# Double-buffering the prologue's row-maximum products across two PSUM tensors and moving constant setup off the start of a raw Bass graph-attention kernel

A Trainium2 kernel in raw Bass, reviewed for correctness before it was run.

## The reference

~~~python
import numpy as np
import jax
import jax.numpy as jnp
def _softmax(x, axis=-1):
    return jax.nn.softmax(x, axis=axis)
def _gelu(x):
    return jax.nn.gelu(x, approximate=True)
def _silu(x):
    return jax.nn.silu(x)
def _sigmoid(x):
    return jax.nn.sigmoid(x)
def _layernorm(x, axis=-1, eps=1e-05):
    m = jnp.mean(x, axis=axis, keepdims=True)
    v = jnp.var(x, axis=axis, keepdims=True)
    return (x - m) / jnp.sqrt(v + eps)
def _scatter_add(tgt, idx, src, axis=0):
    return tgt.at[idx].add(src)
def _segment_sum(src, seg, n):
    return jax.ops.segment_sum(src, seg, n)
kernel_name = 'mk_adj_resnorm_d1_adj_r2_19387d'
def setup_inputs(seed: int=0):
    np.random.seed(seed)
    _w = jnp.asarray
    def _rec_inputs():
        import jax
        import jax.numpy as jnp
        _gk = jax.random.key(seed)
        x = -0.0001071 + 1.001 * jax.random.normal(jax.random.fold_in(_gk, 1), (8, 1500, 64), jnp.float32)
        _a = jax.random.bernoulli(jax.random.fold_in(_gk, 2), 0.00533333, (8, 1500, 1500))
        _af = _a.astype(jnp.float32)
        adj = _af
        return (x, adj)
    x, adj = _rec_inputs()
    def _L0_gnn_setup():
        import jax, jax.numpy as jnp
        import numpy as np
        B, N, F = (2, 1500, 64)
        H, OUT, ATT = (4, 16, 16)
        DENSITY = 0.01
        key = jax.random.key(seed)
        ks = jax.random.split(key, 6)
        h = jax.random.normal(ks[0], (B, N, F), dtype=jnp.float32)
        a = (jax.random.uniform(ks[1], (B, N, N)) < DENSITY).astype(jnp.float32)
        glorot = lambda k, shape: jax.random.uniform(k, shape, jnp.float32, -1.0, 1.0) * jnp.sqrt(6.0 / (shape[-2] + shape[-1]))
        kernel = glorot(ks[2], (H, F, OUT))
        attention_kernel = glorot(ks[3], (H, F, ATT))
        attention_kernel_2 = glorot(ks[4], (H, F, ATT))
        bias = jax.random.normal(ks[5], (1, 1, H, OUT), dtype=jnp.float32) * 0.01
        return {'h': h, 'a': a, 'kernel': kernel, 'attention_kernel': attention_kernel, 'attention_kernel_2': attention_kernel_2, 'bias': bias}
    _L0_gnn_all = _L0_gnn_setup()
    _L0_gnn_in = {k: v for k, v in _L0_gnn_all.items() if k in ('kernel', 'attention_kernel', 'attention_kernel_2', 'bias')}
    del _L0_gnn_all
    return {'x': x, 'adj': adj, 'L0_gnn_kernel': _L0_gnn_in['kernel'], 'L0_gnn_attention_kernel': _L0_gnn_in['attention_kernel'], 'L0_gnn_attention_kernel_2': _L0_gnn_in['attention_kernel_2'], 'L0_gnn_bias': _L0_gnn_in['bias']}
def reference(x, adj, L0_gnn_kernel, L0_gnn_attention_kernel, L0_gnn_attention_kernel_2, L0_gnn_bias):
    import jax
    import jax.numpy as jnp
    def _L0_gnn_ref(h, a, kernel, attention_kernel, attention_kernel_2, bias):
        import jax, jax.numpy as jnp
        import numpy as np
        B, N, F = (2, 1500, 64)
        H, OUT, ATT = (4, 16, 16)
        DENSITY = 0.01
        feats = jnp.einsum('bnf,hfo->bhno', h, kernel)
        f_self = jnp.einsum('bnf,hfd->hbnd', h, attention_kernel)
        f_other = jnp.einsum('bnf,hfd->hbdn', h, attention_kernel_2)
        a_h = a[None]
        scores = jnp.einsum('hbnd,hbdm->hbnm', f_self, f_other)
        masked = a_h * scores
        masked = jnp.where(masked >= 0, masked, 0.2 * masked)
        masked = masked / jnp.sqrt(jnp.float32(ATT))
        masked = masked + jnp.where(a_h == 0, jnp.float32(-1000000000.0), jnp.float32(0.0))
        attn = jax.nn.softmax(masked, axis=-1)
        attn = attn * jnp.where(a_h == 0, jnp.float32(0.0), jnp.float32(1.0))
        attn = jnp.transpose(attn, (1, 0, 2, 3))
        node_features = jnp.einsum('bhnm,bhmo->bhno', attn, feats)
        node_features = node_features + jnp.transpose(bias, (0, 2, 1, 3))
        node_features = jax.nn.relu(node_features)
        node_features = jnp.transpose(node_features, (0, 2, 1, 3))
        return node_features.reshape(-1, N, H * OUT)
    x = _layernorm(x + _L0_gnn_ref(x, adj, L0_gnn_kernel, L0_gnn_attention_kernel, L0_gnn_attention_kernel_2, L0_gnn_bias), axis=-1)
    return x
_drawn_inputs = setup_inputs
def setup_inputs(seed=0):
    import zlib
    import numpy as np
    out = dict(_drawn_inputs(seed))
    spreads = {}
    factors = {'L0_gnn_bias': 7.684}
    for name, (base, spread) in spreads.items():
        noise = np.random.default_rng([zlib.crc32(name.encode()), seed]).standard_normal(out[name].shape)
        drawn = base * np.exp(spread * noise) if base else spread * noise
        out[name] = jnp.asarray(drawn.astype(out[name].dtype))
    for name, factor in factors.items():
        out[name] = (out[name] * factor).astype(out[name].dtype)
    return out
~~~

## The kernel before

This version passed the check below.

~~~python
import concourse.bass as bass
from concourse import mybir
from contextlib import ExitStack
def graph_attention_resnorm(nc: bass.Bass, x: bass.AP, adj: bass.AP, w_value: bass.AP, w_self: bass.AP,
                            w_other: bass.AP, bias: bass.AP, out: bass.AP):
    F32, BF16 = mybir.dt.float32, mybir.dt.bfloat16
    ALU, ACT = mybir.AluOpType, mybir.ActivationFunctionType
    GRAPHS, N, F = x.shape
    HEADS, _, D = w_value.shape
    TILE = 125
    TILES = N // TILE
    CT = 4
    CHUNK = CT * TILE
    CPG = TILES // CT
    CHUNKS = GRAPHS * CPG
    HALF = CHUNK // 2
    STEPS = TILES * 2
    PARTS = 6 * D
    ROWS = PARTS + 3 * HEADS
    MASKED = 1e30
    LOWEST = -1e12
    LOW, HIGH = -400.0, 160.0
    SLOPE, SCALE, EPS = 0.2, D ** -0.5, 1e-5
    EXPS, COLDS = 8, 2
    SHARE = 4
    LAG = 6
    LOOPED = 2 * CPG
    CUT = 16
    TURNS = CHUNKS // LOOPED - 1
    ctx = ExitStack()
    with ctx:
        def sb(name, shape, dt=F32):
            return ctx.enter_context(nc.sbuf_tensor(name, shape, dt))
        def sem(name):
            return ctx.enter_context(nc.semaphore(name))
        eye = sb("eye", [128, 128])
        eye_pair = sb("eye_pair", [TILE, 2, TILE], BF16)
        w_scores = sb("w_scores", [2 * F, 2, HEADS, D])
        w_values = sb("w_values", [2 * F, HEADS, D])
        bias_row = sb("bias_row", [TILE, F])
        own_head = sb("own_head", [128, HEADS], BF16)
        minus_half = sb("minus_half", [TILE, CT])
        adj_in = sb("adj_in", [TILE, CT, N])
        x_in = sb("x_in", [TILE, TILES, F])
        residual = sb("residual", [TILE, CT, F])
        mask = sb("mask", [TILE, CPG, CT, N], BF16)
        q_stack = sb("q_stack", [ROWS, 2, HEADS, N], BF16)
        k_stack = sb("k_stack", [ROWS, 2, HEADS, N], BF16)
        values = sb("values", [TILE, 2, TILES, HEADS, 32])
        x_t = sb("x_t", [2 * F, TILES // 2, TILE])
        part1 = sb("part1", [128, N], BF16)
        part2 = sb("part2", [128, N], BF16)
        part3 = sb("part3", [128, N], BF16)
        rest = sb("rest", [128, N])
        masked_out = sb("masked_out", [TILE, N], BF16)
        top = sb("top", [TILE, 2, CT, HEADS])
        clipped = sb("clipped", [TILE, CT, HEADS])
        minus_shift = sb("minus_shift", [TILE, CT, HEADS])
        shift_rest = sb("shift_rest", [TILE, CT, HEADS])
        shift_parts = sb("shift_parts", [128, CT, 32], BF16)
        shift_blocks = sb("shift_blocks", [128, CT, 32], BF16)
        exps = sb("exps", [TILE, EXPS, 2, 2, HALF])
        colds = sb("colds", [TILE, COLDS, 2, 2, HALF])
        factors = sb("factors", [TILE, COLDS, 2, 2, HALF])
        sums = sb("sums", [128, CHUNK])
        floor_z = sb("floor_z", [TILE, CT, HEADS])
        recip_z = sb("recip_z", [TILE, CT, HEADS])
        hidden = sb("hidden", [TILE, CT, F])
        stats = sb("stats", [TILE, CT, 6])
        moments = sb("moments", [TILE, CT, 2])
        var_eps = sb("var_eps", [TILE, CT])
        rstd = sb("rstd", [TILE, CT])
        normed = sb("normed", [TILE, CT, F])
        scores = ctx.enter_context(nc.psum_tensor("scores", [TILE, 2, 2, 512], F32))
        turn = ctx.enter_context(nc.psum_tensor("turn", [128, 3, 512], F32))
        attended = ctx.enter_context(nc.psum_tensor("attended", [128, 512], F32))
        weights_in = sem("weights_in")
        x_landed = sem("x_landed")
        adj_landed = [sem(f"adj_landed{t}") for t in range(CT)]
        residual_landed = sem("residual_landed")
        stacks_landed = [sem(f"stacks_landed{h}") for h in range(HEADS)]
        shifts_landed = sem("shifts_landed")
        out_landed = sem("out_landed")
        consts_gp = sem("consts_gp")
        consts_ve = sem("consts_ve")
        turn_full = sem("turn_full")
        turn_read = sem("turn_read")
        mask_ready = sem("mask_ready")
        part1_ready = sem("part1_ready")
        part2_ready = sem("part2_ready")
        part3_ready = sem("part3_ready")
        shift_step = sem("shift_step")
        shift_ready = sem("shift_ready")
        blocks_ready = sem("blocks_ready")
        scores_full = sem("scores_full")
        exps_done = sem("exps_done")
        probs_ready = sem("probs_ready")
        factor_ready = sem("factor_ready")
        products_ready = sem("products_ready")
        attended_done = sem("attended_done")
        attended_free = sem("attended_free")
        norm_z = sem("norm_z")
        hidden_step = sem("hidden_step")
        hidden_ready = sem("hidden_ready")
        stats_step = sem("stats_step")
        stats_ready = sem("stats_ready")
        rstd_step = sem("rstd_step")
        normed_ready = sem("normed_ready")
        VALUES_AT = [(1, 4), (1, 10)]
        QP = TILES // 2 // len(VALUES_AT)
        PAIRS = TILES // 4
        pairs_in_turn = turn[:, 0:2, 0:PAIRS * TILE].rearrange("p b (q n) -> p b q n", n=TILE)
        def in_pairs(of, a):
            return of[:, a * N // 2:(a + 1) * N // 2].rearrange("p (q b n) -> p b q n", q=PAIRS, b=2)
        block = ctx.enter_context(nc.Block())
        def turn_uses(i):
            if i < 0:
                return ([(0, "x_t", 0), (0, "q_k", (0, 0)), (0, "q_k", (0, 1))]
                        + [(0, "values", (0, piece)) for piece in range(len(VALUES_AT))]
                        + [(0, "top", (0, t * HEADS + h)) for h in range(HEADS) for t in range(CT)]
                        + [(0, "top", (1, v)) for v in range(CT * HEADS) if top_step(v) < 0])
            uses = []
            if i + 2 < CHUNKS:
                uses += [(STEPS + top_step(v), "top", (i + 2, v)) for v in range(CT * HEADS) if top_step(v) < 0]
            if i + 1 < CHUNKS:
                uses += [(top_step(v), "top", (i + 1, v)) for v in range(CT * HEADS) if top_step(v) >= 0]
            if i > 0:
                uses += [(7, "finish", i - 1)]
            if i % CPG == 0 and i // CPG + 1 < GRAPHS:
                g = i // CPG + 1
                uses += [(10, "x_t", g), (13, "q_k", (g, 0)), (16, "q_k", (g, 1))]
            if i // CPG + 1 < GRAPHS:
                uses += [(u, "values", (i // CPG + 1, piece)) for piece, (c, u) in enumerate(VALUES_AT)
                         if c == i % CPG]
            return sorted(uses, key=lambda u: u[0])
        def top_step(v):
            return v * STEPS // (CT * HEADS) - 10
        use_no = {}
        for i in range(-1, CHUNKS):
            for _, kind, arg in turn_uses(i):
                use_no[kind, arg] = len(use_no) + 1
        use_no["finish", CHUNKS - 1] = len(use_no) + 1
        class Place:
            def __init__(self, k, turn_reg=None):
                self.k, self.reg = k, turn_reg
            def count(self, of):
                if self.reg is None:
                    return of(self.k)
                first, per = of(self.k), of(self.k + LOOPED) - of(self.k)
                assert first > 0 and all(
                    of(self.k + LOOPED * (r + 1)) - of(self.k + LOOPED * r) == per for r in range(TURNS - 1))
                return self.reg * per + first
            def apart(self, eng):
                if self.reg is not None:
                    eng.nop(nofuse=True)
            def graph(self, g):
                if self.reg is None:
                    return g(self.k)
                return self.reg * 2 + g(self.k)
        def walk(eng, step):
            for u in range(CUT):
                step(Place(0), u)
            with eng.Fori(0, TURNS) as reg:
                for s in range(CUT, CUT + LOOPED * STEPS):
                    step(Place(s // STEPS, reg), s % STEPS)
            for s in range(CUT, LOOPED * STEPS):
                step(Place(TURNS * LOOPED + s // STEPS), s % STEPS)
        def maxima(g):
            return g - (g + SHARE - 2) // SHARE
        def par(k):
            return (k // CPG) % 2
        def use(kind, arg_of):
            return lambda i: use_no[kind, arg_of(i)]
        @block.sync
        def _(sp):
            sp.dma_start(x_in[:, :, :], x[0].rearrange("(t p) f -> p t f", p=TILE)).then_inc(x_landed, 16)
            for half in (slice(0, F), slice(F, 2 * F)):
                sp.dma_start(w_scores[half, 0], w_self.rearrange("h f d -> f h d")).then_inc(weights_in, 16)
                sp.dma_start(w_scores[half, 1], w_other.rearrange("h f d -> f h d")).then_inc(weights_in, 16)
                sp.dma_start(w_values[half], w_value.rearrange("h f d -> f h d")).then_inc(weights_in, 16)
            sp.dma_start(bias_row[:, :], bias.rearrange("a b h d -> (a b) (h d)").to_broadcast([TILE, F])
                         ).then_inc(weights_in, 16)
            def load_adj(place, graph, chunk_of_graph, t):
                rows = chunk_of_graph * CHUNK + t * TILE
                sp.dma_start(adj_in[:, t, :], adj[graph, rows:rows + TILE, :]
                             ).then_inc(adj_landed[t], 16)
            def load_stacks(k):
                parts = (part1, part2, part3)
                order = ((0, 0), (0, 1), (0, 2), (1, 0), (1, 1), (2, 0))
                for h in range(HEADS):
                    for g, (pq, pk) in enumerate(order):
                        rows = slice(g * D, (g + 1) * D)
                        sp.dma_start(q_stack[rows, par(k), h, :], parts[pq][h * D:(h + 1) * D, :]
                                     ).then_inc(stacks_landed[h], 16)
                        sp.dma_start(k_stack[rows, par(k), h, :], parts[pk][64 + h * D:64 + (h + 1) * D, :]
                                     ).then_inc(stacks_landed[h], 16)
            def load_shifts(k):
                c = k % CPG
                for b in range(4):
                    n = min(32, TILE - 32 * b)
                    src = shift_blocks[32 * b:32 * b + 3 * HEADS, :, 0:n]
                    for h in range(HEADS):
                        dst = q_stack[PARTS:ROWS, par(k), h, c * CHUNK:(c + 1) * CHUNK].rearrange(
                            "r (t n) -> r t n", t=CT)[:, :, 32 * b:32 * b + n]
                        sp.dma_start(dst, src).then_inc(shifts_landed, 16)
            for t in range(CT):
                load_adj(None, 0, 0, t)
            sp.wait_ge(part3_ready, 1)
            load_stacks(0)
            for t in range(CT):
                sp.wait_ge(mask_ready, t + 1)
                load_adj(None, 0, 1, t)
            sp.wait_ge(blocks_ready, 1)
            load_shifts(0)
            def step(place, u):
                k, static = place.k, place.reg is None
                if u == 0:
                    if not static or k + 2 < CHUNKS:
                        for t in range(CT):
                            sp.wait_ge(mask_ready, place.count(lambda i: CT * (i + 1) + t + 1))
                            load_adj(place, place.graph(lambda i: (i + 2) // CPG), (k + 2) % CPG, t)
                    if k % CPG == 0 and (not static or k // CPG + 1 < GRAPHS):
                        sp.wait_ge(turn_full, place.count(use("x_t", lambda i: i // CPG)))
                        sp.dma_start(x_in[:, :, :],
                                     x[place.graph(lambda i: i // CPG + 1)].rearrange("(t p) f -> p t f", p=TILE)
                                     ).then_inc(x_landed, 16)
                if u == 1 and k % CPG == 1 and (not static or k // CPG + 1 < GRAPHS):
                    sp.wait_ge(part3_ready, place.count(lambda i: i // CPG + 2))
                    load_stacks(k + CPG)
                if u == 15 and (not static or k + 1 < CHUNKS):
                    sp.wait_ge(blocks_ready, place.count(lambda i: i + 2))
                    load_shifts(k + 1)
                if u == 15 and not (static and k == 0):
                    store_chunk(place)
                if u == 15:
                    if not (static and k == 0):
                        sp.wait_ge(hidden_ready, place.count(lambda i: i))
                    rows = (k % CPG) * CHUNK
                    sp.dma_start(residual[:, :, :],
                                 x[place.graph(lambda i: i // CPG), rows:rows + CHUNK, :].rearrange(
                                     "(t p) f -> p t f", p=TILE)).then_inc(residual_landed, 16)
            def store_chunk(place):
                sp.wait_ge(normed_ready, place.count(lambda i: i))
                rows = ((place.k - 1) % CPG) * CHUNK
                sp.dma_start(out[place.graph(lambda i: (i - 1) // CPG), rows:rows + CHUNK, :].rearrange(
                    "(t p) f -> p t f", p=TILE), normed[:, :, :]).then_inc(out_landed, 16)
                sp.wait_ge(out_landed, place.count(lambda i: 16 * i))
            walk(sp, step)
            store_chunk(Place(CHUNKS))
        @block.gpsimd
        def _(gp):
            gp.memset(eye[:, :], 0.0).then_inc(consts_gp, 1)
            gp.memset(eye_pair[:, :, :], 0.0).then_inc(consts_gp, 1)
            gp.memset(minus_half[:, :], -0.5).then_inc(consts_gp, 1)
            gp.memset(own_head[:, :], 1.0).then_inc(consts_gp, 1)
            gp.wait_ge(consts_gp, 4)
            gp.affine_select(out=eye[:, :], in_=eye[:, :], compare_op=ALU.not_equal, fill=1.0, base=0,
                             pattern=[[-1, 128]], channel_multiplier=1).then_inc(consts_gp, 1)
            gp.affine_select(out=eye_pair[:, :, :], in_=eye_pair[:, :, :], compare_op=ALU.not_equal, fill=1.0,
                             base=0, pattern=[[0, 2], [-1, TILE]], channel_multiplier=1).then_inc(consts_gp, 1)
            gp.affine_select(out=own_head[:, :], in_=own_head[:, :], compare_op=ALU.is_ge, fill=0.0, base=-PARTS,
                             pattern=[[-3, HEADS]], channel_multiplier=1).then_inc(consts_gp, 1)
            gp.wait_ge(consts_gp, 7)
            gp.affine_select(out=own_head[:, :], in_=own_head[:, :], compare_op=ALU.is_ge, fill=0.0, base=PARTS + 2,
                             pattern=[[3, HEADS]], channel_multiplier=-1).then_inc(consts_gp, 1)
            gp.wait_ge(consts_gp, 8)
            gp.wait_ge(weights_in, 16 * 7)
            def make_mask(place, ahead, t):
                gp.wait_ge(adj_landed[t], place.count(lambda i: 16 * (i + ahead + 1)))
                place.apart(gp)
                gp.tensor_scalar(mask[:, (place.k + ahead) % CPG, t, :], adj_in[:, t, :], -1.0, MASKED,
                                 ALU.add, ALU.mult).then_inc(mask_ready, 1)
            def split(place, ahead):
                gp.wait_ge(turn_read, place.count(lambda i: use_no["q_k", (i // CPG + ahead, 1)]))
                place.apart(gp)
                gp.tensor_scalar(part2[:, :], rest[:, :], 0.0, 1.0, ALU.add, ALU.mult).then_inc(part2_ready, 1)
                gp.wait_ge(part2_ready, place.count(lambda i: i // CPG + ahead + 1))
                place.apart(gp)
                gp.tensor_tensor(part3[:, :], rest[:, :], part2[:, :], ALU.subtract).then_inc(part3_ready, 1)
            def make_shift(place, ahead):
                def done(m):
                    gp.wait_ge(shift_step, place.count(lambda i: 5 * (i + ahead) + m))
                    place.apart(gp)
                def parts(m):
                    return shift_parts[0:TILE, :, 0:3 * HEADS].rearrange("p t (h m) -> p t h m", m=3)[:, :, :, m]
                gp.wait_ge(turn_read, place.count(lambda i: use_no["top", (i + ahead, CT * HEADS - 1)]))
                place.apart(gp)
                gp.tensor_scalar(clipped[:, :, :], top[:, (place.k + ahead) % 2], HIGH, LOW, ALU.min, ALU.max).then_inc(shift_step, 1)
                done(1)
                gp.tensor_tensor(minus_shift[:, :, :], clipped[:, :, :], top[:, (place.k + ahead) % 2],
                                 ALU.subtract).then_inc(shift_step, 1)
                done(2)
                gp.tensor_scalar(parts(0), minus_shift[:, :, :], 0.0, 1.0, ALU.add, ALU.mult).then_inc(shift_step, 1)
                done(3)
                gp.tensor_tensor(shift_rest[:, :, :], minus_shift[:, :, :], parts(0),
                                 ALU.subtract).then_inc(shift_step, 1)
                done(4)
                gp.tensor_scalar(parts(1), shift_rest[:, :, :], 0.0, 1.0, ALU.add, ALU.mult).then_inc(shift_step, 1)
                done(5)
                gp.tensor_tensor(parts(2), shift_rest[:, :, :], parts(1),
                                 ALU.subtract).then_inc(shift_ready, 1)
            def add_residual(place):
                def done(m):
                    gp.wait_ge(hidden_step, place.count(lambda i: 2 * (i - 1) + m))
                    place.apart(gp)
                gp.wait_ge(turn_read, place.count(lambda i: use_no["finish", i - 1]))
                place.apart(gp)
                gp.tensor_tensor(hidden[:, :, :], hidden[:, :, :],
                                 bias_row[:, :].rearrange("p (a f) -> p a f", a=1).to_broadcast([TILE, CT, F]),
                                 ALU.add).then_inc(hidden_step, 1)
                done(1)
                gp.tensor_scalar(hidden[:, :, :], hidden[:, :, :], 0.0, 1.0, ALU.max,
                                 ALU.mult).then_inc(hidden_step, 1)
                done(2)
                gp.wait_ge(residual_landed, place.count(lambda i: 16 * i))
                place.apart(gp)
                gp.tensor_tensor(hidden[:, :, :], hidden[:, :, :], residual[:, :, :],
                                 ALU.add).then_inc(hidden_ready, 1)
            def norm(place):
                gp.wait_ge(stats_ready, place.count(lambda i: i))
                place.apart(gp)
                gp.tensor_scalar(var_eps[:, :], moments[:, :, 1], EPS, 1.0, ALU.add, ALU.mult).then_inc(rstd_step, 1)
                gp.wait_ge(rstd_step, place.count(lambda i: 2 * (i - 1) + 1))
                place.apart(gp)
                gp.tensor_tensor(rstd[:, :], var_eps[:, :], minus_half[:, :], ALU.pow).then_inc(rstd_step, 1)
                gp.wait_ge(rstd_step, place.count(lambda i: 2 * (i - 1) + 2))
                place.apart(gp)
                for t in range(CT):
                    last = gp.tensor_scalar(normed[:, t, :], hidden[:, t, :], moments[:, t, 0:1], rstd[:, t:t + 1],
                                            ALU.subtract, ALU.mult)
                last.then_inc(normed_ready, 1)
            MASK_STEPS = (0, 2, 4, 6)
            def leaky_product(place, u):
                g = STEPS * place.k + u
                factor = factors[:, (g // SHARE) % COLDS].rearrange("p j h n -> p (j h n)")
                probs = exps[:, g % EXPS].rearrange("p j h n -> p (j h n)")
                gp.wait_ge(exps_done, place.count(lambda i: STEPS * i + u + 1))
                place.apart(gp)
                gp.tensor_scalar(factor, factor, 1.0, None, ALU.max).then_inc(factor_ready, 1)
                gp.wait_ge(factor_ready, place.count(lambda i: (STEPS * i + u) // SHARE + 1))
                place.apart(gp)
                gp.tensor_tensor(probs, probs, factor, ALU.mult).then_inc(products_ready, 1)
            split(Place(0), 0)
            for ahead in range(2):
                for t in range(CT):
                    make_mask(Place(0), ahead, t)
            make_shift(Place(0), 0)
            def step(place, u):
                k, static = place.k, place.reg is None
                if u in MASK_STEPS and (not static or k + 2 < CHUNKS):
                    if u == MASK_STEPS[0] and not (static and k == 0):
                        gp.wait_ge(scores_full, place.count(lambda i: STEPS * i))
                        place.apart(gp)
                    make_mask(place, 2, MASK_STEPS.index(u))
                if u == 8 and not (static and k == 0):
                    add_residual(place)
                if u == 15 and k % CPG == 0 and (not static or k // CPG + 1 < GRAPHS):
                    split(place, 1)
                if u == 14 and not (static and k == 0):
                    norm(place)
                if u == 13 and (not static or k + 1 < CHUNKS):
                    make_shift(place, 1)
                if u % SHARE == 1:
                    leaky_product(place, u)
            walk(gp, step)
            add_residual(Place(CHUNKS))
            gp.wait_ge(out_landed, 16 * (CHUNKS - 1))
            norm(Place(CHUNKS))
        @block.scalar
        def _(act):
            def use_turn(place, kind, arg_of, k, a):
                if kind not in ("x_t", "q_k", "values"):
                    return
                act.wait_ge(turn_full, place.count(use(kind, arg_of)))
                if kind == "x_t":
                    act.copy(x_t[:, :, :].rearrange("f (b q) n -> f b (q n)", b=2),
                             turn[:, 0:2, 0:PAIRS * TILE]).then_inc(turn_read, 1)
                elif kind == "q_k":
                    act.copy(in_pairs(part1, a), pairs_in_turn).then_inc(part1_ready, 1)
                elif kind == "values":
                    for odd in range(2):
                        last = act.copy(values[:, par(k), 2 * a * QP + odd:2 * (a + 1) * QP:2, :, 0:D],
                                        turn[0:TILE, odd, 0:QP * F].rearrange(
                                            "p (q h d) -> p q h d", q=QP, h=HEADS))
                    last.then_inc(turn_read, 1)
            def empty_attended(place):
                act.wait_ge(attended_done, place.count(lambda i: TILES * i))
                act.copy(sums[:, :], attended[:, 0:CHUNK]).then_inc(attended_free, 1)
            for _, kind, arg in turn_uses(-1):
                use_turn(Place(-1), kind, lambda i: arg, 0, arg[1] if kind in ("q_k", "values") else None)
            def step(place, u):
                k, static = place.k, place.reg is None
                g, half = STEPS * k + u, (STEPS * k + u) // 2
                act.wait_ge(scores_full, place.count(lambda i: STEPS * i + u + 1))
                if u % 2 == 0 and not (static and k == 0 and u < EXPS):
                    act.wait_ge(attended_done, place.count(lambda i: (STEPS * i + u) // 2 - EXPS // 2 + 1))
                both = [scores[:, g % 2, :, 0:CHUNK], exps[:, g % EXPS].rearrange("p j h n -> p j (h n)")]
                if u % SHARE == 1:
                    act.activation(both[1], both[0], ACT.Exp, scale=SCALE * SLOPE)
                    if not (static and k == 0 and u < COLDS * SHARE):
                        act.wait_ge(products_ready, place.count(lambda i: (STEPS * i + u) // SHARE - COLDS + 1))
                    act.activation(factors[:, (g // SHARE) % COLDS].rearrange("p j h n -> p j (h n)"), both[0],
                                   ACT.Exp, scale=SCALE * (1 - SLOPE)).then_inc(exps_done, 1)
                else:
                    act.activation(both[1], both[0], ACT.Exp, scale=SCALE)
                    if not (static and k == 0 and maxima(u) < COLDS):
                        act.wait_ge(probs_ready, place.count(lambda i: maxima(STEPS * i + u) - COLDS + 1))
                    act.activation(colds[:, maxima(g) % COLDS].rearrange("p j h n -> p j (h n)"), both[0],
                                   ACT.Exp, scale=SCALE * SLOPE).then_inc(exps_done, 1)
                if u == LAG - 1 and not (static and k == 0):
                    empty_attended(place)
                for s, kind, arg in turn_uses(k + (LOOPED if not static else 0)):
                    if s == u:
                        if kind in ("q_k", "values"):
                            use_turn(place, kind, lambda i: (i // CPG + 1, arg[1]), k + CPG, arg[1])
                        else:
                            use_turn(place, kind, lambda i: i // CPG + 1, k + CPG, None)
            walk(act, step)
            empty_attended(Place(CHUNKS))
        @block.vector
        def _(ve):
            ve.memset(values[:, :, :, :, :], 0.0).then_inc(consts_ve, 1)
            ve.wait_ge(consts_ve, 1)
            ve.memset(values[:, :, :, :, D:D + 1], 1.0).then_inc(consts_ve, 1)
            ve.memset(shift_parts[:, :, :], 0.0).then_inc(consts_ve, 1)
            ve.wait_ge(consts_gp, 8)
            for p in range(2):
                ve.tensor_copy(k_stack[PARTS:ROWS, p], own_head[PARTS:ROWS, :].rearrange(
                    "r (h a) -> r h a", a=1).to_broadcast([3 * HEADS, HEADS, N])).then_inc(consts_ve, 1)
            def top_of(place, ahead, v):
                t, h, chunk = v // HEADS, v % HEADS, place.k + ahead
                c = chunk % CPG
                if h == 0:
                    ve.wait_ge(mask_ready, place.count(lambda i: CT * (i + ahead) + t + 1))
                if v == 0 and not (place.reg is None and chunk < 2):
                    ve.wait_ge(shift_ready, place.count(lambda i: i + ahead - 1))
                ve.wait_ge(turn_full, place.count(lambda i: use_no["top", (i + ahead, v)]))
                place.apart(ve)
                ve.tensor_tensor_reduce(
                    out=masked_out[:, :].rearrange("p (a m) -> p a m", a=CPG), in0=turn[0:TILE, :, 0:CHUNK],
                    in1=mask[:, c, t, :].rearrange("p (a m) -> p a m", a=CPG), scale=1.0, scalar=LOWEST,
                    op0=ALU.add, op1=ALU.max, accum_out=top[:, chunk % 2, t, h:h + 1]).then_inc(turn_read, 1)
            def rest_of(place, g_of, a):
                ve.wait_ge(part1_ready, place.count(lambda i: 2 * g_of(i) + a + 1))
                for odd in range(2):
                    last = ve.tensor_tensor(in_pairs(rest, a)[:, odd], pairs_in_turn[:, odd],
                                            in_pairs(part1, a)[:, odd], ALU.subtract)
                last.then_inc(turn_read, 1)
            def finish(place):
                ve.wait_ge(turn_full, place.count(lambda i: use_no["finish", i - 1]))
                both = turn[0:TILE, 0, :].rearrange("p (t h d) -> p t h d", t=CT, h=HEADS)
                ve.tensor_scalar(floor_z[:, :, :], both[:, :, :, D], 1e-30, None, ALU.max).then_inc(norm_z, 1)
                ve.wait_ge(norm_z, place.count(lambda i: 2 * (i - 1) + 1))
                ve.reciprocal(recip_z[:, :, :], floor_z[:, :, :]).then_inc(norm_z, 1)
                ve.wait_ge(norm_z, place.count(lambda i: 2 * (i - 1) + 2))
                ve.tensor_tensor(hidden[:, :, :].rearrange("p t (h d) -> p (t h) d", h=HEADS),
                                 turn[0:TILE, 0, :].rearrange("p (t d) -> p t d", d=32)[:, :, 0:D],
                                 recip_z[:, :, :].rearrange("p t (h a) -> p (t h) a", a=1).to_broadcast(
                                     [TILE, CT * HEADS, D]),
                                 ALU.mult).then_inc(turn_read, 1)
            def statistics(place):
                ve.wait_ge(hidden_ready, place.count(lambda i: i))
                for t in range(CT):
                    last = ve.bn_stats(stats[:, t, :], hidden[:, t, :])
                last.then_inc(stats_step, 1)
                ve.wait_ge(stats_step, place.count(lambda i: i))
                place.apart(ve)
                for t in range(CT):
                    last = ve.bn_aggr(moments[:, t, :], stats[:, t, :])
                last.then_inc(stats_ready, 1)
            def transpose_shifts(place, ahead):
                ve.wait_ge(shift_ready, place.count(lambda i: i + ahead + 1))
                place.apart(ve)
                ve.transpose(shift_blocks[:, :, :].rearrange("p t r -> p (t r)"),
                             shift_parts[:, :, :].rearrange("p t r -> p (t r)")).then_inc(blocks_ready, 1)
            for a in range(2):
                rest_of(Place(0), lambda i: 0, a)
            for _, kind, arg in turn_uses(-1):
                if kind == "top":
                    top_of(Place(0), arg[0], arg[1])
                if arg == (0, CT * HEADS - 1):
                    transpose_shifts(Place(0), 0)
            def step(place, u):
                k, static = place.k, place.reg is None
                for s, kind, arg in turn_uses(k + (LOOPED if not static else 0)):
                    if s == u and kind == "top":
                        top_of(place, 1 if top_step(arg[1]) >= 0 else 2, arg[1])
                    elif s == u and kind == "q_k":
                        rest_of(place, lambda i: i // CPG + 1, arg[1])
                    elif s == u and kind == "finish":
                        finish(place)
                if u == 13 and not (static and k == 0):
                    statistics(place)
                if u == 15 and (not static or k + 1 < CHUNKS):
                    transpose_shifts(place, 1)
                if u % SHARE != 1:
                    g = STEPS * k + u
                    ve.wait_ge(exps_done, place.count(lambda i: STEPS * i + u + 1))
                    ve.tensor_tensor(exps[:, g % EXPS].rearrange("p j h n -> p (j h n)"),
                                     exps[:, g % EXPS].rearrange("p j h n -> p (j h n)"),
                                     colds[:, maxima(g) % COLDS].rearrange("p j h n -> p (j h n)"),
                                     ALU.max).then_inc(probs_ready, 1)
            walk(ve, step)
            ve.wait_ge(normed_ready, CHUNKS - 1)
            finish(Place(CHUNKS))
            statistics(Place(CHUNKS))
        @block.tensor
        def _(pe):
            def product_in_turn(place, kind, arg_of, no_of, v, k):
                if not (place.reg is None and no_of(place.k) == 1):
                    pe.wait_ge(turn_read, place.count(lambda i: no_of(i) - 1))
                if kind == "x_t":
                    pe.wait_ge(x_landed, place.count(lambda i: 16 * (arg_of(i) + 1)))
                    place.apart(pe)
                    for q in range(TILES // 2):
                        last = pe.transpose(turn[:, q // PAIRS, (q % PAIRS) * TILE:(q % PAIRS + 1) * TILE],
                                            x_in[:, 2 * q:2 * q + 2, :].rearrange("p b f -> p (b f)"),
                                            eye[0:TILE, 0:TILE])
                elif kind == "q_k":
                    pe.wait_ge(turn_read, place.count(lambda i: use_no["x_t", arg_of(i)]))
                    for odd in range(2):
                        half = slice(odd * F, (odd + 1) * F)
                        last = pe.matmul(turn[:, odd, 0:PAIRS * TILE],
                                         w_scores[half, :, :, :].rearrange("f a h d -> f (a h d)"),
                                         x_t[half, v * PAIRS:(v + 1) * PAIRS, :].rearrange("f q n -> f (q n)"),
                                         start=True, stop=True)
                elif kind == "values":
                    for q in range(QP):
                        for odd in range(2):
                            half = slice(odd * F, (odd + 1) * F)
                            last = pe.matmul(turn[0:TILE, odd, q * F:(q + 1) * F], x_t[half, v * QP + q, :],
                                             w_values[half, :, :].rearrange("f h d -> f (h d)"),
                                             start=True, stop=True)
                elif kind == "top":
                    t, h = v // HEADS, v % HEADS
                    if t == 0:
                        pe.wait_ge(stacks_landed[h], place.count(lambda i: 16 * 12 * (arg_of(i) // CPG + 1)))
                    n0 = (k % CPG) * CHUNK + t * TILE
                    for a in range(CPG):
                        last = pe.matmul(turn[0:TILE, a, 0:CHUNK], q_stack[0:PARTS, par(k), h, n0:n0 + TILE],
                                         k_stack[0:PARTS, par(k), h, a * CHUNK:(a + 1) * CHUNK],
                                         start=True, stop=True)
                elif kind == "finish":
                    pe.wait_ge(attended_free, place.count(lambda i: arg_of(i) + 1))
                    place.apart(pe)
                    for t in range(CT):
                        last = pe.transpose(turn[0:TILE, 0, t * 128:(t + 1) * 128], sums[:, t * TILE:(t + 1) * TILE],
                                            eye[:, :])
                last.then_inc(turn_full, 1)
            def attend(place, mt):
                k = place.k
                pe.wait_ge(probs_ready, place.count(lambda i: maxima(STEPS * i + 2 * mt + 2)))
                if (2 * mt + 1) % SHARE == 1:
                    pe.wait_ge(products_ready, place.count(lambda i: (STEPS * i + 2 * mt + 1) // SHARE + 1))
                if mt == 0 and not (place.reg is None and k == 0):
                    pe.wait_ge(attended_free, place.count(lambda i: i))
                for h in range(HEADS):
                    g = STEPS * k + 2 * mt + h // 2
                    last = pe.matmul(attended[32 * h:32 * h + 32, 0:CHUNK], values[:, par(k), mt, h, :],
                                     exps[:, g % EXPS, :, h % 2, :], start=mt == 0, stop=mt == TILES - 1,
                                     skip_group_check=True)
                last.then_inc(attended_done, 1)
            pe.wait_ge(weights_in, 16 * 7)
            pe.wait_ge(consts_gp, 8)
            pe.wait_ge(consts_ve, 5)
            for _, kind, arg in turn_uses(-1):
                chunk, v = arg if kind in ("top", "q_k", "values") else (arg, None)
                product_in_turn(Place(0), kind, lambda i: chunk, use(kind, lambda i: arg), v, chunk)
            def step(place, u):
                k, static = place.k, place.reg is None
                g, mt, pair = STEPS * k + u, u // 2, u % 2
                c, p = k % CPG, par(k)
                if u == 0:
                    pe.wait_ge(mask_ready, place.count(lambda i: CT * (i + 1)))
                    pe.wait_ge(shifts_landed, place.count(lambda i: 16 * 4 * HEADS * (i + 1)))
                if not (static and k == 0 and u < 2):
                    pe.wait_ge(exps_done, place.count(lambda i: STEPS * i + u - 1))
                m = slice(mt * TILE, (mt + 1) * TILE)
                for j in range(2):
                    for s in range(2):
                        pe.matmul(scores[:, g % 2, j, 0:CHUNK].rearrange("m (h n) -> m h n", h=2)[
                                      :, :, s * TILE:(s + 1) * TILE],
                                  mask[:, c, 2 * j + s, m], eye_pair[:, :, :], start=s == 0, stop=False,
                                  skip_group_check=True)
                    for hp in range(2):
                        h, n0 = 2 * pair + hp, c * CHUNK + j * HALF
                        last = pe.matmul(scores[:, g % 2, j, hp * HALF:(hp + 1) * HALF], k_stack[:, p, h, m],
                                         q_stack[:, p, h, n0:n0 + HALF], start=False, stop=True,
                                         skip_group_check=True)
                last.then_inc(scores_full, 1)
                if u % 2 == 0:
                    if u >= LAG:
                        attend(place, mt - LAG // 2)
                    elif not (static and k == 0):
                        attend(Place(k - 1, place.reg), TILES + mt - LAG // 2)
                for s, kind, arg in turn_uses(k + (LOOPED if not static else 0)):
                    if s != u:
                        continue
                    if kind == "top":
                        v = arg[1]
                        ahead = 1 if top_step(v) >= 0 else 2
                        product_in_turn(place, kind, lambda i: i + ahead, lambda i: use_no["top", (i + ahead, v)], v,
                                        k + ahead)
                    elif kind == "finish":
                        product_in_turn(place, kind, lambda i: i - 1, lambda i: use_no["finish", i - 1], None, k)
                    elif kind in ("q_k", "values"):
                        product_in_turn(place, kind, lambda i: i // CPG + 1,
                                        lambda i, kind=kind: use_no[kind, (i // CPG + 1, arg[1])], arg[1], k + CPG)
                    else:
                        product_in_turn(place, kind, lambda i: i // CPG + 1,
                                        lambda i, kind=kind: use_no[kind, i // CPG + 1], None, k + CPG)
            walk(pe, step)
            for mt in range(TILES - LAG // 2, TILES):
                attend(Place(CHUNKS - 1), mt)
            product_in_turn(Place(CHUNKS), "finish", lambda i: i - 1, lambda i: use_no["finish", i - 1], None, CHUNKS)
_INS = ['x', 'adj', 'L0_gnn_kernel', 'L0_gnn_attention_kernel', 'L0_gnn_attention_kernel_2', 'L0_gnn_bias']
def kernel(**inputs):
    import numpy as _np
    import concourse.bacc as _bacc
    from concourse import mybir as _mybir
    from concourse.bass_utils import run_bass_kernel_spmd as _run
    nc = _bacc.Bacc("TRN2", target_bir_lowering=False, num_devices=1)
    arrays, args = {}, []
    for name in _INS:
        a = _np.ascontiguousarray(inputs[name])
        arrays[f"in_{name}_dram"] = a
        args.append(nc.dram_tensor(f"in_{name}_dram", a.shape, _mybir.dt.from_np(a.dtype), kind="ExternalInput").ap())
    shape = tuple(inputs['x'].shape)
    args.append(nc.dram_tensor("out_0_dram", shape, _mybir.dt.float32, kind="ExternalOutput").ap())
    graph_attention_resnorm(nc, *args)
    r = _run(nc, [arrays], core_ids=[0])
    return r.results[0]["out_0_dram"]
~~~

## The change

Before the main walk, the first 23 "top" products (masked score maxima for chunk 0 and part of chunk 1) shared the three banks of `turn`, so TensorE and VectorE took strict turns. The change sends every second early product to three of the four `scores` banks, which are idle until the first score step. TensorE may then run one product ahead of VectorE's reduction, and `masked_out` gets a second half to match. The constant rows of `k_stack` are now filled after the first `rest_of` work, so TensorE starts on three constant increments instead of five and waits for the rest at the first score step.

~~~diff
--- before.py
+++ after.py
@@ -51,9 +51,9 @@
         part1 = sb("part1", [128, N], BF16)
         part2 = sb("part2", [128, N], BF16)
         part3 = sb("part3", [128, N], BF16)
         rest = sb("rest", [128, N])
-        masked_out = sb("masked_out", [TILE, N], BF16)
+        masked_out = sb("masked_out", [TILE, 2, N], BF16)
         top = sb("top", [TILE, 2, CT, HEADS])
         clipped = sb("clipped", [TILE, CT, HEADS])
         minus_shift = sb("minus_shift", [TILE, CT, HEADS])
         shift_rest = sb("shift_rest", [TILE, CT, HEADS])
@@ -73,8 +73,9 @@
         normed = sb("normed", [TILE, CT, F])
         scores = ctx.enter_context(nc.psum_tensor("scores", [TILE, 2, 2, 512], F32))
         turn = ctx.enter_context(nc.psum_tensor("turn", [128, 3, 512], F32))
         attended = ctx.enter_context(nc.psum_tensor("attended", [128, 512], F32))
+        scores_banks = scores[:, :, :, :].rearrange("m s j n -> m (s j) n")
         weights_in = sem("weights_in")
         x_landed = sem("x_landed")
         adj_landed = [sem(f"adj_landed{t}") for t in range(CT)]
         residual_landed = sem("residual_landed")
@@ -139,8 +140,11 @@
         for i in range(-1, CHUNKS):
             for _, kind, arg in turn_uses(i):
                 use_no[kind, arg] = len(use_no) + 1
         use_no["finish", CHUNKS - 1] = len(use_no) + 1
+        early_tops = [arg for _, kind, arg in turn_uses(-1) if kind == "top"]
+        def in_scores(arg):
+            return arg in early_tops and early_tops.index(arg) % 2 == 1
         class Place:
             def __init__(self, k, turn_reg=None):
                 self.k, self.reg = k, turn_reg
             def count(self, of):
@@ -422,12 +426,8 @@
             ve.memset(values[:, :, :, :, :], 0.0).then_inc(consts_ve, 1)
             ve.wait_ge(consts_ve, 1)
             ve.memset(values[:, :, :, :, D:D + 1], 1.0).then_inc(consts_ve, 1)
             ve.memset(shift_parts[:, :, :], 0.0).then_inc(consts_ve, 1)
-            ve.wait_ge(consts_gp, 8)
-            for p in range(2):
-                ve.tensor_copy(k_stack[PARTS:ROWS, p], own_head[PARTS:ROWS, :].rearrange(
-                    "r (h a) -> r h a", a=1).to_broadcast([3 * HEADS, HEADS, N])).then_inc(consts_ve, 1)
             def top_of(place, ahead, v):
                 t, h, chunk = v // HEADS, v % HEADS, place.k + ahead
                 c = chunk % CPG
                 if h == 0:
@@ -435,10 +435,11 @@
                 if v == 0 and not (place.reg is None and chunk < 2):
                     ve.wait_ge(shift_ready, place.count(lambda i: i + ahead - 1))
                 ve.wait_ge(turn_full, place.count(lambda i: use_no["top", (i + ahead, v)]))
                 place.apart(ve)
+                banks = scores_banks if place.reg is None and in_scores((chunk, v)) else turn
                 ve.tensor_tensor_reduce(
-                    out=masked_out[:, :].rearrange("p (a m) -> p a m", a=CPG), in0=turn[0:TILE, :, 0:CHUNK],
+                    out=masked_out[:, int(banks is not turn), :].rearrange("p (a m) -> p a m", a=CPG), in0=banks[0:TILE, 0:CPG, 0:CHUNK],
                     in1=mask[:, c, t, :].rearrange("p (a m) -> p a m", a=CPG), scale=1.0, scalar=LOWEST,
                     op0=ALU.add, op1=ALU.max, accum_out=top[:, chunk % 2, t, h:h + 1]).then_inc(turn_read, 1)
             def rest_of(place, g_of, a):
                 ve.wait_ge(part1_ready, place.count(lambda i: 2 * g_of(i) + a + 1))
@@ -474,8 +475,12 @@
                 ve.transpose(shift_blocks[:, :, :].rearrange("p t r -> p (t r)"),
                              shift_parts[:, :, :].rearrange("p t r -> p (t r)")).then_inc(blocks_ready, 1)
             for a in range(2):
                 rest_of(Place(0), lambda i: 0, a)
+            ve.wait_ge(consts_gp, 8)
+            for p in range(2):
+                ve.tensor_copy(k_stack[PARTS:ROWS, p], own_head[PARTS:ROWS, :].rearrange(
+                    "r (h a) -> r h a", a=1).to_broadcast([3 * HEADS, HEADS, N])).then_inc(consts_ve, 1)
             for _, kind, arg in turn_uses(-1):
                 if kind == "top":
                     top_of(Place(0), arg[0], arg[1])
                 if arg == (0, CT * HEADS - 1):
@@ -506,10 +511,11 @@
             statistics(Place(CHUNKS))
         @block.tensor
         def _(pe):
             def product_in_turn(place, kind, arg_of, no_of, v, k):
+                early = place.reg is None and kind == "top" and (k, v) in early_tops[1:]
                 if not (place.reg is None and no_of(place.k) == 1):
-                    pe.wait_ge(turn_read, place.count(lambda i: no_of(i) - 1))
+                    pe.wait_ge(turn_read, place.count(lambda i: no_of(i) - (2 if early else 1)))
                 if kind == "x_t":
                     pe.wait_ge(x_landed, place.count(lambda i: 16 * (arg_of(i) + 1)))
                     place.apart(pe)
                     for q in range(TILES // 2):
@@ -535,10 +541,11 @@
                     t, h = v // HEADS, v % HEADS
                     if t == 0:
                         pe.wait_ge(stacks_landed[h], place.count(lambda i: 16 * 12 * (arg_of(i) // CPG + 1)))
                     n0 = (k % CPG) * CHUNK + t * TILE
+                    banks = scores_banks if place.reg is None and in_scores((k, v)) else turn
                     for a in range(CPG):
-                        last = pe.matmul(turn[0:TILE, a, 0:CHUNK], q_stack[0:PARTS, par(k), h, n0:n0 + TILE],
+                        last = pe.matmul(banks[0:TILE, a, 0:CHUNK], q_stack[0:PARTS, par(k), h, n0:n0 + TILE],
                                          k_stack[0:PARTS, par(k), h, a * CHUNK:(a + 1) * CHUNK],
                                          start=True, stop=True)
                 elif kind == "finish":
                     pe.wait_ge(attended_free, place.count(lambda i: arg_of(i) + 1))
@@ -561,9 +568,9 @@
                                      skip_group_check=True)
                 last.then_inc(attended_done, 1)
             pe.wait_ge(weights_in, 16 * 7)
             pe.wait_ge(consts_gp, 8)
-            pe.wait_ge(consts_ve, 5)
+            pe.wait_ge(consts_ve, 3)
             for _, kind, arg in turn_uses(-1):
                 chunk, v = arg if kind in ("top", "q_k", "values") else (arg, None)
                 product_in_turn(Place(0), kind, lambda i: chunk, use(kind, lambda i: arg), v, chunk)
             def step(place, u):
@@ -572,8 +579,11 @@
                 c, p = k % CPG, par(k)
                 if u == 0:
                     pe.wait_ge(mask_ready, place.count(lambda i: CT * (i + 1)))
                     pe.wait_ge(shifts_landed, place.count(lambda i: 16 * 4 * HEADS * (i + 1)))
+                if static and g == 0:
+                    pe.wait_ge(consts_ve, 5)
+                    pe.wait_ge(turn_read, max(use_no["top", arg] for arg in early_tops if in_scores(arg)))
                 if not (static and k == 0 and u < 2):
                     pe.wait_ge(exps_done, place.count(lambda i: STEPS * i + u - 1))
                 m = slice(mt * TILE, (mt + 1) * TILE)
                 for j in range(2):
~~~

## The check

The check is the build for the chip, then a run in the instruction-level simulator with its race detector on. The run must end, and the outputs must be finite and agree with the reference within bounds. The ways it can end:

A. it passes
B. a data race: two accesses to the same memory (SBUF, PSUM or DRAM) that nothing orders, a PSUM bank conflict among them
C. a semaphore race: a wait that different increments can meet, or an increment or clear that is not ordered with a wait and can change what the wait sees
D. deadlock or hang: instructions wait on each other for ever, whether the build finds the cycle, the simulator stops, or the run times out
E. NaN or inf turns up in an output or on the way
F. wrong values: finite, but they differ from the reference by more than the check allows
G. a read of memory that was never written or still holds another tile's data, or an access out of bounds
H. the build refuses the kernel: no space, an operand or instruction that the hardware rules do not allow, or a check of the builder such as low-precision accumulation
I. the chip stops the program with an error

## The review, before the run

**Early uses.** `turn_uses(-1)` numbers x_t as 1, q_k as 2 and 3, and values as 4 and 5. The 16 tops of chunk 0 take 6 to 21. `top_step(v)` is negative for v = 0..6, so seven tops of chunk 1 take 22 to 28. Odd indices of `early_tops` (uses 7, 9, …, 27) go to `scores_banks` and even ones (6, 8, …, 28) to `turn`. Producer and consumer both choose through `in_scores` on the same (chunk, v).

**Reuse of the two PSUM sets.** An early top waits for `no_of(i) - 2`. Use 8 overwrites `turn` after `turn_read >= 6`, and use 9 overwrites `scores` after 7. Use 7 needs only 5, and nothing used `scores` before it. Use 6 is left out by `early_tops[1:]` and keeps the strict wait for 5, which covers ACT's last values copy. Use 29, top (1,7), is not early and waits for 28. TensorE and VectorE therefore work in different banks.

**Handing `scores` to the main walk.** At `static and g == 0` TensorE waits for the largest in-scores use, 27, before its first mask matmul. Step 1 follows in program order. Use 28 may still be read then, but it lies in `turn`. ACT reads `scores` only after `scores_full`.

**Semaphore counts.** Uses 6 to 28 are all released by VectorE in program order, so `turn_read` has one ordered incrementer there. ACT's increments 1, 4 and 5 are complete before use 6 or 7 starts. TensorE alone raises `turn_full`. GpSimd's wait for `use_no["top", (0, 15)]` = 21 still means all of chunk 0's maxima.

**`masked_out`.** VectorE's use n is now ordered only after its own use n−2, so consecutive reductions may overlap. The two halves alternate with that parity. Use 28 writes half 0; use 29 also writes half 0, but follows `turn_read >= 28` through TensorE. The `top` outputs are distinct columns.

**Constants.** The first three `consts_ve` increments are both `values` memsets and `shift_parts`. TensorE's wait for 3 orders them before ACT's values copies through `turn_full`. The copies into `k_stack[PARTS:ROWS]` are increments 4 and 5, awaited before the first matmul that reads all 108 rows. The tops read `k_stack[0:PARTS]` and the stack DMAs write rows 0 to 95, so overlap in time touches disjoint partitions.

**Deadlock.** `rest_of` needs `part1_ready`, then TensorE, then `consts_ve >= 3` and `consts_gp >= 8`, all of which come before it. The moved `consts_gp` wait depends on GpSimd alone. `transpose_shifts(Place(0), 0)` needs `shift_ready`, which needs `turn_read >= 21`, already issued. TensorE's waits for 5 and 27 concern VectorE work that does not depend on the first score step.

**Loop.** `early` and both bank choices require `place.reg is None`. Static places after the prologue name chunk 1 with v ≥ 7 or later chunks, none of them early. Loop counts and banks are unchanged.

**Shapes and space.** `m s j n -> m (s j) n` merges contiguous dimensions into four 2 KiB banks, and columns 0:500 of three are used. PSUM stays at 4 + 3 + 1 = 8 banks. SBUF rises by 3,000 bytes to about 203.6 KB per partition. The Trainium skill's SBUF page gives about 208 KiB (212,992 bytes) usable.

**Numerics.** Operands and reductions are the same; only their addresses change.

**Least trusted place.** The handover of `scores` at g = 0 and the overlap of neighbouring VectorE reductions. The wait for 27 and the two halves of `masked_out` close both.

Chances: A 91%, B 3%, C 2%, D 1%, E 0.5%, F 1%, G 0.5%, H 1%, I 0%.

Forecast: A

## The result

The version passed the check.

## An earlier try

An earlier version of this change failed with a data race:

~~~text
RaceCondition: Single-core race (core 0)
WRITE(masked_out) without proper synchronization with prior op WRITE(masked_out) which is DVE instruction #10, but this WRITE is only synchronized with DVE instructions through #7.
Prior Instruction I-4257 : DVE TENSOR_TENSOR_REDUCE_ADD_MAX wait:S[turn_full]>=6 out=[dt.bfloat16@masked_out_set:[[1500, 125], [1, 1500]], dt.float32@top_set:[[32, 125], [1, 1]]] in=[dt.float32@turn_set:[[1536, 125], [512, 3], [1, 500]], dt.bfloat16@mask_set:[[18000, 125], [1, 1500]], -1000000000000, 1] isa_opcode=174 verify=True op_name=TENSOR_TENSOR_REDUCE_ADD_MAX rd1_en=True subdim=0 shape=CustomDveShape.TTSS imm2=0.0 row=1 perf_max=0 stateful=False 
Current Instruction I-4260 : DVE TENSOR_TENSOR_REDUCE_ADD_MAX wait:S[turn_full]>=7 out=[dt.bfloat16@masked_out_set:[[1500, 125], [1, 1500]], dt.float32@top_set+4:[[32, 125], [1, 1]]] in=[dt.float32@scores_set:[[2048, 125], [512, 3], [1, 500]], dt.bfloat16@mask_set+1500:[[18000, 125], [1, 1500]], -1000000000000, 1] isa_opcode=174 verify=True op_name=TENSOR_TENSOR_REDUCE_ADD_MAX rd1_en=True subdim=0 shape=CustomDveShape.TTSS imm2=0.0 row=1 perf_max=0 stateful=False 
~~~

From that version to this one:

~~~diff
--- before.py
+++ after.py
@@ -52,7 +52,7 @@
         part2 = sb("part2", [128, N], BF16)
         part3 = sb("part3", [128, N], BF16)
         rest = sb("rest", [128, N])
-        masked_out = sb("masked_out", [TILE, N], BF16)
+        masked_out = sb("masked_out", [TILE, 2, N], BF16)
         top = sb("top", [TILE, 2, CT, HEADS])
         clipped = sb("clipped", [TILE, CT, HEADS])
         minus_shift = sb("minus_shift", [TILE, CT, HEADS])
@@ -438,7 +438,7 @@
                 place.apart(ve)
                 banks = scores_banks if place.reg is None and in_scores((chunk, v)) else turn
                 ve.tensor_tensor_reduce(
-                    out=masked_out[:, :].rearrange("p (a m) -> p a m", a=CPG), in0=banks[0:TILE, 0:CPG, 0:CHUNK],
+                    out=masked_out[:, int(banks is not turn), :].rearrange("p (a m) -> p a m", a=CPG), in0=banks[0:TILE, 0:CPG, 0:CHUNK],
                     in1=mask[:, c, t, :].rearrange("p (a m) -> p a m", a=CPG), scale=1.0, scalar=LOWEST,
                     op0=ALU.add, op1=ALU.max, accum_out=top[:, chunk % 2, t, h:h + 1]).then_inc(turn_read, 1)
             def rest_of(place, g_of, a):
~~~

## Which parts matter

Each of these was run through the same check:

- the change without its part at lines 426 to 440 (from `ve.wait_ge(consts_gp, 8)`) of the kernel before: was refused by the build ("ValueError: Input dims and shape must have the same length. input_dims = [["p"], ["a", "m"]], input_shape = [125, 2, 1500] /   line 643, in kernel: graph_attention_resnorm(nc, *args) /   line 424, in graph_attention_resnorm: @block.vector")
- the change without its part at lines 478 to 478 (from `for _, kind, arg in turn_uses(-1):`) of the kernel before: deadlocked ("DeadlockException: Deadlock detected! / simulate(): machine quiescent with 32 timeline(s) still parked — deadlock: /   core 0 I-11349: parked on DeviceAcquire { device: Engine { engine: DVE, component: WAIT_STAGE }, role: OTHER, parts: DeviceParts { mask: 65535, mode: 0 } }")
- the change without its part at lines 565 to 576 (from `pe.wait_ge(consts_ve, 5)`) of the kernel before: deadlocked ("DeadlockException: Deadlock detected! / simulate(): machine quiescent with 35 timeline(s) still parked — deadlock: /   core 0 I-2124: parked on SemWait { wait: SyncWait { sync_type: semaphore, id: 115, ant_name: Some("turn_full"), wait_mode: sem_ge_imm, wait_value: Some(1), wait_reg: None }, receive_overhead_ns: 8 }")

## Why

The riskiest place is `masked_out`. In the version before the change, each early product waited for the previous reduction through `no_of(i) - 1`, so consecutive writes of that scratch tile were ordered through TensorE. The new wait, `no_of(i) - (2 if early else 1)`, orders use n only behind use n−2.

The earlier try shows what follows when the tile is not split. The race names DVE instruction #10, which waits for `turn_full` ≥ 6, and a second reduction that waits for `turn_full` ≥ 7. Counting VectorE's work without its waits gives three memsets (1 to 3), four `rest_of` subtractions (4 to 7), two `k_stack` copies (8, 9), and then the first top at 10. Use 7 waits only for `turn_read` ≥ 5, whose latest VectorE increment is the last subtraction, #7. The message states the same limit: "only synchronized with DVE instructions through #7".

The fix indexes `masked_out[:, int(banks is not turn), :]`. The half now alternates with the PSUM choice, so two early writes of one half are two uses apart, which is the distance the wait covers. One index serves both because `in_scores` alternates strictly over `early_tops`. Results go to separate columns of `top`. The run with lines 426 to 440 left out stopped at the build over a dimension mismatch, so it says only that the tile's shape and its use must change together.

The second place is the order of the `k_stack` fills and TensorE's start. In the run that left out lines 565 to 576, `pe.wait_ge(consts_ve, 5)` stood before TensorE's first product. VectorE's fills, increments 4 and 5, stood after `rest_of`. `rest_of` waits for `part1_ready`; ScalarE raises that only after its waits on `turn_full`, and TensorE had not raised it. The printed park on `turn_full` with value 1 fits this cycle. Lowering the wait to 3 breaks it, because the three memsets depend on nothing from TensorE.

In the run that left out line 478, the fills were gone, so `consts_ve` stopped at 3. TensorE's `pe.wait_ge(consts_ve, 5)` stands after the prologue, at `static and g == 0`, and could not be met. The run deadlocked.

The third place is the handover of `scores`. Use 28 waits for `turn_read` ≥ 26, so without the added `turn_read` line only use 27's reduction could still be reading `scores`. The first mask matmuls write two of the three banks it reads. The wait for the largest in-scores use, 27, closes that. Dropping this line alone should give a race (not run).

A smaller slip is `early_tops` in place of `early_tops[1:]`. Use 6 would then wait for 4 and overwrite `turn` while ScalarE's last values copy may still read it (not run).

The runs do not show whether `pe.wait_ge(consts_ve, 5)` at g = 0 is needed for ordering, or whether the wait for 27 is. Both were only removed together with the change from 5 to 3, and that run deadlocked first. Nothing shown measures whether the overlap saves time.

## On a chip

The pass shows that the accesses are ordered in the simulator, not how the chip behaves. By the Trainium skill's PSUM page, two engines in one bank and quadrant at the same time raise an error, and the run completes with status 1004; the code keeps TensorE and VectorE in different banks during the overlap, but no chip run is shown. The reduction's support on the chip and any time saved are likewise not shown.

## The review in hindsight

The forecast was right. The deciding step is "VectorE's use n is now ordered only after its own use n−2, so consecutive reductions may overlap. The two halves alternate with that parity." That is the hazard the earlier try ran into, found without relying on VectorE's queue order, and the line that removes it.

The deadlock paragraph traced `rest_of` to `part1_ready`, TensorE and `consts_ve >= 3`. That is the chain which closes into a cycle when the wait stays at 5, as the run without lines 565 to 576 bears out.

The review also named the handover of `scores` at g = 0 as a place of least trust and tied it to the wait for 27. It could have added that use 28's own wait already gives 26, which leaves use 27 as the only reduction at risk.

## What to carry to other kernels

When a wait is loosened to let a producer run one item further ahead, list every buffer that the old wait ordered as a side effect, scratch outputs included; for each that overlapping items would share, give every such item its own copy or put another ordering in place. Off TensorE, do not count on one engine's queue order to separate two writes to the same bytes: the race detector refused it here for two consecutive VectorE reductions. When setup work moves later in one engine's stream, recheck every wait on its increments: the setup must still be ordered before the first use of what it writes. If a wait stays ahead of work that the setup now depends on, the engines deadlock.
